# A change to a kernel

A Trainium2 kernel in raw Bass. Each change is traced through the code before it is run; then its result is given, and at the end why.

## The inputs

From the reference program:

~~~python
kernel_name = 'mk_audio_tower_d1_tok_audfeat512_r4_ef332b'
~~~

The reference program's inputs, by name, type and shape:

~~~text
x: float32 [8, 375, 23]
L0_tok_W: float32 [128, 115]
L0_tok_b: float32 [128]
L0_attn_ln_g: float32 [128]
L0_attn_ln_b: float32 [128]
L0_attn_w_qkv: float32 [128, 1536]
L0_attn_w_out: float32 [512, 128]
L0_attn_b_out: float32 [128]
L0_attn_w_res: float32 [8, 1, 33, 1]
L0_ffn_positions: float32 [128, 128]
L0_ffn_scales: float32 [128]
L0_ffn_value_weight: float32 [128, 128, 128]
L0_ffn_out_W: float32 [128, 128]
L0_ffn_out_b: float32 [128]
~~~

## The kernel

This version passes the check below. Parts that the changes do not touch are left out, as marked.

~~~python
from contextlib import ExitStack
import concourse.bass as bass
from concourse import mybir
F32 = mybir.dt.float32
F32R = mybir.dt.float32r
ALU = mybir.AluOpType
ACT = mybir.ActivationFunctionType
AX_X = mybir.AxisListType.X
RMAX = bass.bass_isa.ReduceOp.max
P = 128
B, T, CTX, DIN = 8, 371, 5, 23
KW = CTX * DIN
HEADS, DH, M = 8, 64, 64
PAIRS = HEADS // 2
HM = HEADS * M
PM = PAIRS * M
NP = 384
PAD = NP - T
L = NP // M
TPB = NP // P
TILES = B * TPB
TAPS = 33
HALF = TAPS // 2
CW = P + TAPS - 1
WPAD = P - 1 + TAPS + P - 1
ITERS = 6
EPS = 1e-5
GRP = 4
CHUNKS = P // GRP
YBANKS = 6
SCALE = DH ** -0.5
ZR = 4
DCH = CHUNKS // 2
def audio_tower(nc, xt, tok_wt, tok_b, ln_g, ln_b, w_qkv, w_qk_t, w_out, b_out, w_res, pos_t,
                scales, vw, out_wt, out_b, ident_in, out):
    with ExitStack() as ctx:
        def sb(name, shape, dt=F32, at=ctx):
            return at.enter_context(nc.sbuf_tensor(name, shape, dt))
        def sem(name):
            return ctx.enter_context(nc.semaphore(name))
        bank = [ctx.enter_context(nc.psum_tensor(f"bank{i}", [P, 512], F32)) for i in range(8)]
        ident = sb("ident", [P, P])
# ... lines 43 to 66 left out
        crc = sb("crc", [P, 2])
# ... lines 68 to 71 left out
        ARENA = 30600
# ... lines 73 to 88 left out
        cursor = [0]
        def take(*dims):
            n = 1
            for d in dims:
                n *= d
            at = cursor[0]
            cursor[0] += n
            assert cursor[0] <= ARENA, cursor[0]
            v = arena[:, at:at + n]
            if len(dims) == 2:
                v = v.rearrange("p (a b) -> p a b", b=dims[1])
            elif len(dims) == 3:
                v = v.rearrange("p (a b c) -> p a b c", b=dims[1], c=dims[2])
            elif len(dims) == 4:
                v = v.rearrange("p (a b c d) -> p a b c d", b=dims[1], c=dims[2], d=dims[3])
            return v
        wv = take(HM)
        wo = take(PAIRS, P)
        toe = take(HEADS, CW)
        yT = take(B, NP)
        Aq = take(B, HEADS, M)
        Bk = take(B, HEADS, M)
        ztt = take(B, PM)
        zn = take(B, PM)
        mark = cursor[0] - B * PM
        xaT = take(B, PM)
        after_x = cursor[0]
        xa = take(B, PM)
        hT = take(B, NP)
        win = take(B, T)
        cursor[0] -= B * T
        xin = take(TILES, P)
        ylT = take(B * M)
        wqk = take(2 * HM)
        wqkT = take(2 * PAIRS, P)
        klT = zn.rearrange("p b c -> p (b c)").rearrange("p (a m) -> p a m", m=B * M)
        qlT = hT.rearrange("p b t -> p (b t)")[:, 0:PAIRS * B * M].rearrange("p (a m) -> p a m", m=B * M)
        yn = hT.rearrange("p b (i c) -> p b i c", c=P)
        cursor[0] = after_x
        S = take(B, PM)
        T1 = take(B, PM)
        T2 = take(B, PM)
        T3 = take(B, PM)
        eyes = take(3, M)
        cursor[0] = mark
        yTb = take(2, NP)
        Ab = take(2, HM)
        Bb = take(2, HM)
        ztb = take(2, PM)
        e1 = take(TPB, HEADS, M)
        a1T = take(PAIRS, NP)
        e3 = take(PAIRS, NP)
        e3T = take(TPB, PAIRS, P)
        vb = take(TPB, HM)
        resT = take(PAIRS, NP)
# ... lines 144 to 147 left out
        s1 = take(TPB, HEADS)
        rr1 = take(TPB, HEADS)
        m3 = take(PAIRS)
        s3 = take(PAIRS)
        rr3 = take(PAIRS)
        def half(x):
            return slice(64 * (x % 2), 64 * (x % 2) + 64)
        s = {n: sem(n) for n in """ld_x ld_id ld_vec ld_attn ld_ffn ld_v
        tok_mm relu_done bn_step bn_root hn_done hT_mm h_copied ln_step ln_root
        xin_done yn_done h_plus y_mm y_evac pads_zero yl_done
        qk_mm qk_evac fold_mm fold_evac sim2_mm sm2_step xa_exp xa_done xaT_mm xaT_evac
        cmax_step cmax_all z0_done const_done
        S_mm S_done T1_done T2_mm T2_done T3_mm T3_done z_mm z_done
        staged sim1_mm v_mm sim3_mm conv_mm e3T_mm uT_mm a1T_mm uw_mm gw_mm out1_mm
        s1_sub s1_norm e1_exp e3_max e3_exp v_evac conv_evac e3T_evac uT_evac rr3_done a1_norm a1T_evac
        uw_evac gw_evac h1_done
        p2_in p2_mm p2_done f_stat f_root u_done u_mm uT_done u2_done d_mm d2_step d_root f_step f_exp fs_step a_done hb_done waits_passed
        vhi_done vlo_done xhi_done xlo_done ast_done pad_tile y_done_f acc_step zact_done accp_step
        o_sum_done oT_mm oT_evac o_mm fin_done stored0 stored1 stored2""".split()}
        def need(eng, name, value):
            if not isinstance(value, int) or value > 0:
                eng.wait_ge(s[name], value)
        def linker(eng, name):
            count = [0]
            def link(ins):
                count[0] += 1
                ins.then_inc(s[name], 1)
                eng.wait_ge(s[name], count[0])
            return link
        def rounds(eng, n, body):
            body(0)
            with eng.Fori(1, n) as i:
                body(i)
        reach = [(max(0, P * i - HALF), min(NP, P * i + P + HALF), P * i - HALF) for i in range(TPB)]
        block = ctx.enter_context(nc.Block())
        @block.sync
        def _(sp):
            for i in range(CTX):
                sp.dma_start(win[i * DIN:(i + 1) * DIN], xt[:, :, i:i + T]).then_inc(s["ld_x"], 16)
            sp.dma_start(tokW[:], tok_wt).then_inc(s["ld_x"], 16)
            sp.dma_start(vec[:, 0:1], tok_b).then_inc(s["ld_vec"], 16)
            sp.dma_start(ident[:], ident_in).then_inc(s["ld_id"], 16)
            sp.dma_start(vec[:, 1:2], ln_g).then_inc(s["ld_vec"], 16)
            sp.dma_start(vec[:, 2:3], ln_b).then_inc(s["ld_vec"], 16)
            sp.dma_start(bout[:], b_out.partition_broadcast(P)).then_inc(s["ld_vec"], 16)
            sp.dma_start(posT[:], pos_t).then_inc(s["ld_ffn"], 16)
# ... lines 194 to 196 left out
            sp.wait_ge(s["tok_mm"], B)
            sp.dma_start(wqk, w_qkv[:, 0:2 * HM]).then_inc(s["ld_attn"], 16)
            sp.dma_start(wqkT, w_qk_t).then_inc(s["ld_attn"], 16)
            sp.dma_start(wv, w_qkv[:, 2 * HM:3 * HM]).then_inc(s["ld_attn"], 16)
            sp.dma_start(wo, w_out.rearrange("(a p) n -> p a n", p=P)).then_inc(s["ld_attn"], 16)
            sp.dma_start(toe, w_res).then_inc(s["ld_attn"], 16)
# ... lines 203 to 216 left out
        def _(pe):
            def settle():
                pe.sem_inc(s["waits_passed"], 1)
            pe.wait_ge(s["ld_x"], 16 * (CTX + 1))
            for b in range(B):
                pe.matmul(bank[b][:, 0:T], tokW[:], win[0:KW, b, :], start=True, stop=True).then_inc(s["tok_mm"], 1)
            pe.wait_ge(s["relu_done"], 1)
            pe.wait_ge(s["p2_in"], 3)
            pe.matmul(bank[0][:, 0:P], ones[:], possq[:], start=True, stop=True).then_inc(s["p2_mm"], 1)
            pe.wait_ge(s["ld_id"], 16)
            pe.wait_ge(s["p2_done"], 1)
# ... lines 228 to 240 left out
            for k in range(2 * PAIRS):
                pe.wait_ge(s["y_evac"], k + 1)
                pe.matmul(bank[k][:], wqk[:, k * P:(k + 1) * P], ylT, start=True, stop=True).then_inc(s["qk_mm"], 1)
            pe.wait_ge(s["qk_evac"], 2 * PAIRS)
            for b in range(B):
# ... lines 246 to 254 left out
                    mm = pe.matmul(bank[b][r, p * M:(p + 1) * M], xa[r, b, p * M:(p + 1) * M],
                                   ident[r, r], start=True, stop=True)
                mm.then_inc(s["xaT_mm"], 1)
            for k in range(2 * HEADS):
                hd = k % HEADS
                r, p = half(hd), hd // 2
                pe.wait_ge(s["xaT_evac"], k + 1 if k < B else B)
                if k >= 8:
                    pe.wait_ge(s["fold_evac"], k - 7)
                src, w0 = (klT, 0) if k < HEADS else (qlT, PAIRS)
                pe.matmul(bank[k % 8][:], wqkT[r, w0 + p, :], src[r, p, :], start=True, stop=True)\
                    .then_inc(s["fold_mm"], 1)
            def pinv(it):
                for b in range(B):
                    if isinstance(it, int):
                        pe.wait_ge(s["fold_evac"], B + b + 1)
                        pe.wait_ge(s["z0_done"], 1)
                    need(pe, "z_done", it * B + (b + 1 - B))
                    settle()
                    for hd in range(HEADS):
                        r, c = half(hd), slice(hd // 2 * M, hd // 2 * M + M)
                        mm = pe.matmul(bank[b][r, c], xaT[r, b, c], zn[r, b, c], start=True, stop=True)
                    mm.then_inc(s["S_mm"], 1)
                for b in range(B):
                    pe.wait_ge(s["T1_done"], it * B + (b + 1))
                    settle()
                    for hd in range(HEADS):
                        r, c = half(hd), slice(hd // 2 * M, hd // 2 * M + M)
                        mm = pe.matmul(bank[b][r, c], S[r, b, c], T1[r, b, c], start=True, stop=True)
                    mm.then_inc(s["T2_mm"], 1)
                for b in range(B):
                    pe.wait_ge(s["T2_done"], it * B + (b + 1))
                    settle()
                    for hd in range(HEADS):
                        r, c = half(hd), slice(hd // 2 * M, hd // 2 * M + M)
                        mm = pe.matmul(bank[b][r, c], S[r, b, c], T2[r, b, c], start=True, stop=True)
                    mm.then_inc(s["T3_mm"], 1)
                for b in range(B):
                    pe.wait_ge(s["T3_done"], it * B + (b + 1))
                    settle()
                    for hd in range(HEADS):
                        r, c = half(hd), slice(hd // 2 * M, hd // 2 * M + M)
                        ct = slice(PM + hd // 2 * M, PM + hd // 2 * M + M)
                        pe.matmul(bank[b][r, c], ztt[r, b, c], T3[r, b, c], start=True, stop=True)
                        mm = pe.matmul(bank[b][r, ct], T3[r, b, c], ztt[r, b, c], start=True, stop=True)
                    mm.then_inc(s["z_mm"], 1)
            rounds(pe, ITERS, pinv)
            pe.wait_ge(s["z_done"], ITERS * B)
            def attend(b, par):
                pe.wait_ge(s["staged"], b + 1)
                for i in range(TPB):
                    need(pe, "a1T_evac", TPB * b + (i + 1 - TPB))
                    pe.matmul(bank[i][:], yTb[:, par, i * P:(i + 1) * P], Ab[:, par, :],
                              start=True, stop=True).then_inc(s["sim1_mm"], 1)
                need(pe, "conv_evac", PAIRS * b)
                need(pe, "uT_evac", 2 * b)
                need(pe, "uw_evac", b)
                for i in range(TPB):
                    pe.matmul(bank[3 + i][:], yTb[:, par, i * P:(i + 1) * P], wv, start=True, stop=True)\
                        .then_inc(s["v_mm"], 1)
                need(pe, "gw_evac", b)
                need(pe, "h1_done", b)
                for p in range(PAIRS):
                    if p >= 2:
                        pe.wait_ge(s["e3_exp"], PAIRS * b + (p - 1))
                    pe.matmul(bank[6 + p % 2][:, 0:NP], Bb[:, par, p * P:(p + 1) * P], yTb[:, par, :],
                              start=True, stop=True).then_inc(s["sim3_mm"], 1)
                for p in range(PAIRS):
                    if p == 3:
# ... lines 324 to 348 left out
                def a1_transposed(i):
                    pe.wait_ge(s["a1_norm"], TPB * b + (i + 1))
                    for p in range(PAIRS):
                        t = pe.transpose(bank[i][:, p * P:(p + 1) * P],
                                         e1[:, i, 2 * p:2 * p + 2, :].rearrange("p a m -> p (a m)"), ident[:])
                    t.then_inc(s["a1T_mm"], 1)
# ... lines 355 to 382 left out
            def two(it):
                for par in range(2):
                    attend(2 * it + par, par)
# ... lines 386 to 400 left out
            def tile_products(it, k):
# ... lines 402 to 405 left out
                for c in range(CHUNKS):
# ... lines 407 to 416 left out
                    pe.matmul(bk[:], xhi[:, k, :], v_lo[:, n, :], start=False, stop=False)
                    pe.matmul(bk[:], xlo[:, k, :], v_hi[:, n, :], start=False, stop=True).then_inc(s["y_done_f"], 1)
                    if c == 12 and not first:
                        turn_out(tau - 1, (k - 1) % TPB)
                    if c == 18 and not first:
                        project_out(tau - 1)
            def turn_out(tau, k):
                pe.wait_ge(s["o_sum_done"], tau + 1)
                need(pe, "oT_evac", tau)
                pe.transpose(bank[6][:, 0:P], o_sum[:, k, :], ident[:]).then_inc(s["oT_mm"], 1)
            def project_out(tau):
                pe.wait_ge(s["oT_evac"], tau + 1)
                need(pe, "fin_done", tau)
                pe.matmul(bank[7][:, 0:P], oT[:], outWT[:], start=True, stop=True).then_inc(s["o_mm"], 1)
            def three(it):
                for k in range(TPB):
                    tile_products(it, k)
# ... lines 434 to 437 left out
        def _(act):
            act.wait_ge(s["ld_vec"], 16 * 4)
            for b in range(B):
                act.wait_ge(s["tok_mm"], b + 1)
                act.activation(hT[:, b, PAD:NP], bank[b][:, 0:T], ACT.Relu, bias=vec[:, 0:1]).then_inc(s["relu_done"], 1)
            act.wait_ge(s["bn_step"], B + 2)
            act.activation(bnr[:, 1:2], bnr[:, 0:1], ACT.Sqrt).then_inc(s["bn_root"], 1)
            for b in range(B):
                act.wait_ge(s["hT_mm"], b + 1)
                act.activation(h[:, TPB * b:TPB * (b + 1), :].rearrange("p i c -> p (i c)"), bank[b][:, 0:NP],
                               ACT.Copy).then_inc(s["h_copied"], 1)
            act.wait_ge(s["ln_step"], 1)
            act.activation(sq[:], tsm[:], ACT.Sqrt).then_inc(s["ln_root"], 1)
            act.wait_ge(s["ln_step"], 5)
            act.activation(sq[:], tsm[:], ACT.Sqrt).then_inc(s["ln_root"], 1)
            for b in range(B):
                act.wait_ge(s["y_mm"], b + 1)
                act.activation(yT[:, b, PAD:NP], bank[b][:, PAD:NP], ACT.Identity, bias=vec[:, 2:3],
                               scale=vec[:, 1:2]).then_inc(s["y_evac"], 1)
            for k in range(2 * PAIRS):
                act.wait_ge(s["qk_mm"], k + 1)
                dst, scale = (qlT[:, k, :], SCALE / L) if k < PAIRS else (klT[:, k - PAIRS, :], 1.0 / L)
                act.activation(dst, bank[k][:], ACT.Copy, scale=scale).then_inc(s["qk_evac"], 1)
            for b in range(B):
                act.wait_ge(s["sm2_step"], 2 * (b + 1))
                act.activation(xa[:, b, :], xa[:, b, :], ACT.Exp).then_inc(s["xa_exp"], 1)
            for b in range(B):
                act.wait_ge(s["xaT_mm"], b + 1)
                act.activation(xaT[:, b, :], bank[b][:, 0:PM], ACT.Copy).then_inc(s["xaT_evac"], 1)
            for k in range(2 * HEADS):
                act.wait_ge(s["fold_mm"], k + 1)
                dst, scale = (Aq, SCALE) if k < HEADS else (Bk, 1.0)
                act.activation(dst[:, :, k % HEADS, :], bank[k % 8][:].rearrange("p (b m) -> p b m", m=M),
                               ACT.Copy, scale=scale).then_inc(s["fold_evac"], 1)
            def pinv(it):
                for b in range(B):
                    act.wait_ge(s["S_mm"], it * B + (b + 1))
                    act.activation(S[:, b, :], bank[b][:, 0:PM], ACT.Copy).then_inc(s["S_done"], 1)
                for b in range(B):
                    act.wait_ge(s["z_mm"], it * B + (b + 1))
                    act.activation(zn[:, b, :], bank[b][:, 0:PM], ACT.Copy)
                    act.activation(ztt[:, b, :], bank[b][:, PM:2 * PM], ACT.Copy).then_inc(s["z_done"], 1)
            act.wait_ge(s["z0_done"], 1)
            rounds(act, ITERS, pinv)
            def attend(b, par):
                for i in range(TPB):
                    act.wait_ge(s["v_mm"], TPB * b + (i + 1))
                    act.activation(vb[:, i, :], bank[3 + i][:], ACT.Copy).then_inc(s["v_evac"], 1)
                for i in range(TPB):
                    act.wait_ge(s["s1_sub"], 2 * TPB * b + (2 * i + 2))
                    act.activation(e1[:, i], e1[:, i], ACT.Exp).then_inc(s["e1_exp"], 1)
                for p in range(PAIRS):
                    act.wait_ge(s["e3_max"], PAIRS * b + (p + 1))
                    act.activation(e3[:, p, :], bank[6 + p % 2][:, 0:NP], ACT.Exp, bias=m3[:, p:p + 1],
                                   accum_out=s3[:, p:p + 1]).then_inc(s["e3_exp"], 1)
                for p in range(PAIRS):
                    act.wait_ge(s["conv_mm"], PAIRS * b + (p + 1))
                    act.activation(resT[:, p, :], bank[3 + p % 3][:, 0:NP], ACT.Copy).then_inc(s["conv_evac"], 1)
                for i in range(TPB):
                    if i == 2:
                        act.wait_ge(s["gw_mm"], b + 1)
                        act.activation(gw.rearrange("p a c -> p (a c)"), bank[6][:], ACT.Copy).then_inc(s["gw_evac"], 1)
                    act.wait_ge(s["a1T_mm"], TPB * b + (i + 1))
                    act.activation(a1T[:, :, i * P:(i + 1) * P], bank[i][:].rearrange("p (a t) -> p a t", t=P),
                                   ACT.Copy).then_inc(s["a1T_evac"], 1)
            def two(it):
                for par in range(2):
                    attend(2 * it + par, par)
# ... lines 506 to 509 left out
            for b in range(B):
# ... lines 511 to 517 left out
                act.activation(uT[:, TPB * b:TPB * (b + 1), :].rearrange("p i c -> p (i c)"), bank[b % 2][:, 0:NP],
                               ACT.Copy).then_inc(s["uT_done"], 1)
            for b in range(B):
                act.wait_ge(s["d2_step"], 2 * (b + 1))
# ... lines 522 to 530 left out
            def stage(tau, k):
                act.activation(xhi[:, k, :], uT[:, bass.ds(tau, 1), :].rearrange("p a c -> p (a c)"), ACT.Copy)\
                    .then_inc(s["xhi_done"], 1)
            stage(0, 0)
            for c in range(CHUNKS):
                n = slice(GRP * c, GRP * c + GRP)
                act.activation(v_hi[:, n, :], v_raw[:, n, :], ACT.Copy).then_inc(s["vhi_done"], 1)
            def weigh(it, k):
                tau = TPB * it + k
                act.wait_ge(s["ast_done"], tau + 1)
                for m in range(DCH):
# ... lines 542 to 544 left out
                    for j in range(GRP):
                        n = GRP * c + j
                        ins = act.activation(zring[:, m % ZR, j * P:(j + 1) * P],
                                             bank[(2 * k + c) % YBANKS][:, j * P:(j + 1) * P], ACT.Copy,
                                             scale=a_st[:, k, n:n + 1])
                    ins.then_inc(s["zact_done"], 1)
                    if m == 7 and not (isinstance(it, int) and k == 0):
                        turn_out(tau - 1)
# ... lines 553 to 555 left out
            def turn_out(tau):
                act.wait_ge(s["oT_mm"], tau + 1)
                need(act, "o_mm", tau)
                act.activation(oT[:], bank[6][:, 0:P], ACT.Copy).then_inc(s["oT_evac"], 1)
            def three(it):
                for k in range(TPB):
                    weigh(it, k)
# ... lines 563 to 565 left out
        def _(pool):
            pool.memset(hT[:, :, 0:PAD], 0.0).then_inc(s["const_done"], 1)
            pool.memset(yT[:, :, 0:PAD], 0.0).then_inc(s["pads_zero"], 1)
            pool.memset(ones[:], 1.0).then_inc(s["p2_in"], 1)
            pool.wait_ge(s["ld_vec"], 16 * 4)
            for b in range(B):
                pool.wait_ge(s["yn_done"], TPB * (b + 1))
                blk = slice(TPB * b, TPB * (b + 1))
                pool.tensor_tensor(h[:, blk, :], h[:, blk, :], xin[:, blk, :], ALU.add).then_inc(s["h_plus"], 1)
                pool.wait_ge(s["h_plus"], 2 * b + 1)
                pool.tensor_tensor(h[:, blk, :], h[:, blk, :], bout[:, None, :].to_broadcast([P, TPB, P]), ALU.add)\
                    .then_inc(s["h_plus"], 1)
            pool.wait_ge(s["cmax_step"], 4)
            pool.partition_all_reduce(cmxa[:], cmx[:], P, RMAX).then_inc(s["cmax_all"], 1)
            pool.wait_ge(s["fold_mm"], 2 * HEADS)
            pool.wait_ge(s["z0_done"], 1)
            for j, value in enumerate((7.0, 15.0, 3.25)):
                for r in (half(0), half(1)):
                    ins = pool.tensor_scalar(eyes[r, j, :], ident[r, r], value, None, ALU.mult)
            ins.then_inc(s["const_done"], 1)
            def stage(b, par):
                need(pool, "out1_mm", b - 1)
                one = bass.ds(b, 1)
                pool.tensor_copy(yTb[:, par:par + 1, :], yT[:, one, :])
                pool.tensor_copy(Ab[:, par:par + 1, :], Aq[:, one].rearrange("p a h m -> p a (h m)"))
                pool.tensor_copy(Bb[:, par:par + 1, :], Bk[:, one].rearrange("p a h m -> p a (h m)"))
                pool.tensor_copy(ztb[:, par:par + 1, :], ztt[:, one, :]).then_inc(s["staged"], 1)
            def attend(b, par):
                stage(b, par)
                for i in range(TPB):
                    pool.wait_ge(s["s1_norm"], 2 * TPB * b + (2 * i + 2))
                    pool.tensor_tensor(e1[:, i], e1[:, i], rr1[:, i, :, None].to_broadcast([P, HEADS, M]), ALU.mult)\
                        .then_inc(s["a1_norm"], 1)
            def two(it):
                for par in range(2):
                    attend(2 * it + par, par)
            pool.wait_ge(s["z_done"], ITERS * B)
            rounds(pool, B // 2, two)
            pool.wait_ge(s["out1_mm"], B)
            pool.wait_ge(s["h1_done"], B)
            pool.memset(uT[:, TILES, :], 0.0)
            pool.memset(at_all[:, TILES, :], 0.0).then_inc(s["pad_tile"], 1)
            pool.wait_ge(s["pad_tile"], 1)
            def stage_a(tau, k):
                pool.tensor_copy(a_st[:, k, :], at_all[:, bass.ds(tau, 1), :].rearrange("p a c -> p (a c)"))\
                    .then_inc(s["ast_done"], 1)
            def add_up(it, k):
                tau = TPB * it + k
                part = acc[:, k, 8:12, :].rearrange("p j c -> p (j c)")
                need(pool, "o_sum_done", tau - 2)
                for m in range(1, DCH):
# ... lines 617 to 619 left out
                    else:
                        pool.wait_ge(s["accp_step"], (DCH - 1) * tau + (m - 1))
                        ins = pool.tensor_tensor(part, part, zring[:, m % ZR, :], ALU.add)
                    ins.then_inc(s["accp_step"], 1)
                    if m == 8:
                        need(pool, "acc_step", DCH * (tau - 1))
# ... lines 626 to 629 left out
            def three(it):
                for k in range(TPB):
                    add_up(it, k)
            rounds(pool, B, three)
        @block.vector
        def _(dve):
            dve.wait_ge(s["ld_ffn"], 16 * 4)
            dve.tensor_scalar(posT2[:], posT[:], -2.0, None, ALU.mult).then_inc(s["p2_in"], 1)
            dve.tensor_tensor(possq[:], posT[:], posT[:], ALU.mult).then_inc(s["p2_in"], 1)
            dve.wait_ge(s["const_done"], 1)
            bn = linker(dve, "bn_step")
            for b in range(B):
                dve.wait_ge(s["relu_done"], b + 1)
                dve.bn_stats(bnst[:, b, :], hT[:, b, PAD:NP]).then_inc(s["bn_step"], 1)
            dve.wait_ge(s["bn_step"], B)
            dve.bn_aggr(bnmv[:], bnst[:].rearrange("p b k -> p (b k)")).then_inc(s["bn_step"], 1)
            dve.wait_ge(s["bn_step"], B + 1)
            dve.tensor_scalar(bnr[:, 0:1], bnmv[:, 1:2], EPS, None, ALU.add).then_inc(s["bn_step"], 1)
            dve.wait_ge(s["p2_mm"], 1)
            dve.tensor_copy(p2row[:], bank[0][:, 0:P]).then_inc(s["p2_done"], 1)
# ... lines 650 to 652 left out
            for b in range(B):
                dve.tensor_scalar(hT[:, b, PAD:NP], hT[:, b, PAD:NP], bnmv[:, 0:1], bnr[:, 0:1],
                                  ALU.subtract, ALU.mult).then_inc(s["hn_done"], 1)
            for b in range(B):
                dve.wait_ge(s["h_copied"], b + 1)
                for i in range(TPB):
                    t = TPB * b + i
                    ins = dve.bn_stats(st6[:, t, :], h[:, t, :])
            ins.then_inc(s["xin_done"], 1)
            dve.wait_ge(s["xin_done"], 1)
            for t in range(TILES):
                ins = dve.bn_aggr(mv[:, t, :], st6[:, t, :])
            ins.then_inc(s["xin_done"], 1)
            dve.wait_ge(s["xin_done"], 2)
            ln = linker(dve, "ln_step")
# ... lines 668 to 675 left out
            for b in range(B):
                for i in range(TPB):
                    t = TPB * b + i
                    ins = dve.tensor_scalar(xin[:, t, :], h[:, t, :], mv[:, t, 0:1], r0[:, t:t + 1],
                                            ALU.subtract, ALU.mult)
                ins.then_inc(s["xin_done"], 1)
            dve.wait_ge(s["hT_mm"], B)
            for b in range(B):
# ... lines 684 to 689 left out
            for b in range(B):
                dve.wait_ge(s["y_evac"], b + 1)
                dve.tensor_reduce(ylT[:, b * M:(b + 1) * M], yT[:, b, :].rearrange("p (m l) -> p m l", l=L),
                                  AX_X, ALU.add).then_inc(s["yl_done"], 1)
            sm = linker(dve, "sm2_step")
            for b in range(B):
# ... lines 696 to 707 left out
                dve.tensor_tensor(blk, blk, tot[:, :, None].to_broadcast([P, PAIRS, M]), ALU.mult)\
                    .then_inc(s["xa_done"], 1)
            dve.wait_ge(s["xa_done"], B)
            cm = linker(dve, "cmax_step")
            cm(dve.tensor_reduce(rsx[:, 0, :], xa.rearrange("p b (a m) -> p (b a) m", m=M), AX_X, ALU.add))
            dve.wait_ge(s["xaT_evac"], B)
            cm(dve.tensor_reduce(rsx[:, 1, :], xaT.rearrange("p b (a m) -> p (b a) m", m=M), AX_X, ALU.add))
            cm(dve.tensor_reduce(cmx[:], rsx[:], AX_X, ALU.max))
            cm(dve.tensor_copy(crc[:], cmx[:]))
            dve.wait_ge(s["cmax_all"], 1)
            cm(dve.tensor_tensor(crc[:, 0:1], cmxa[:, 0:1], cmxa[:, 1:2], ALU.mult))
            cm(dve.reciprocal(crc[:, 1:2], crc[:, 0:1]))
            dve.wait_ge(s["fold_mm"], 2 * HEADS)
            dve.tensor_scalar(zn, xaT, crc[:, 1:2], None, ALU.mult)
            dve.tensor_scalar(ztt, xa, crc[:, 1:2], None, ALU.mult).then_inc(s["z0_done"], 1)
            def times_eye(j):
                return eyes[:, j, None, :].to_broadcast([P, PAIRS, M])
            def by_pair(x):
                return x.rearrange("p (a m) -> p a m", m=M)
            def pinv(it):
                for b in range(B):
                    dve.wait_ge(s["S_done"], it * B + (b + 1))
                    dve.tensor_tensor(by_pair(T1[:, b, :]), times_eye(0), by_pair(S[:, b, :]), ALU.subtract)\
                        .then_inc(s["T1_done"], 1)
                for b in range(B):
                    dve.wait_ge(s["T2_mm"], it * B + (b + 1))
                    dve.tensor_tensor(by_pair(T2[:, b, :]), times_eye(1), by_pair(bank[b][:, 0:PM]), ALU.subtract)\
                        .then_inc(s["T2_done"], 1)
                for b in range(B):
                    dve.wait_ge(s["T3_mm"], it * B + (b + 1))
                    dve.scalar_tensor_tensor(by_pair(T3[:, b, :]), by_pair(bank[b][:, 0:PM]), -0.25, times_eye(2),
                                             ALU.mult, ALU.add).then_inc(s["T3_done"], 1)
            dve.wait_ge(s["const_done"], 2)
            rounds(dve, ITERS, pinv)
            def attend(b, par):
                for i in range(TPB):
                    sims = bank[i][:].rearrange("p (a m) -> p a m", m=M)
                    dve.wait_ge(s["sim1_mm"], TPB * b + (i + 1))
                    dve.tensor_reduce(m1[:, i, :], sims, AX_X, ALU.max).then_inc(s["s1_sub"], 1)
                    dve.wait_ge(s["s1_sub"], 2 * TPB * b + (2 * i + 1))
                    dve.tensor_tensor(e1[:, i], sims, m1[:, i, :, None].to_broadcast([P, HEADS, M]), ALU.subtract)\
                        .then_inc(s["s1_sub"], 1)
                for p in range(PAIRS):
                    dve.wait_ge(s["sim3_mm"], PAIRS * b + (p + 1))
                    dve.tensor_reduce(m3[:, p:p + 1], bank[6 + p % 2][:, 0:NP], AX_X, ALU.max, negate=True)\
                        .then_inc(s["e3_max"], 1)
                for i in range(TPB):
                    dve.wait_ge(s["e1_exp"], TPB * b + (i + 1))
                    dve.tensor_reduce(s1[:, i, :], e1[:, i], AX_X, ALU.add).then_inc(s["s1_norm"], 1)
                    dve.wait_ge(s["s1_norm"], 2 * TPB * b + (2 * i + 1))
                    dve.reciprocal(rr1[:, i, :], s1[:, i, :]).then_inc(s["s1_norm"], 1)
                dve.wait_ge(s["e3_exp"], PAIRS * b + PAIRS)
                dve.reciprocal(rr3, s3).then_inc(s["rr3_done"], 1)
                for p in range(PAIRS):
                    dve.wait_ge(s["e3T_mm"], PAIRS * b + (p + 1))
                    dve.tensor_copy(e3T[:, :, p, :], bank[6 + p % 2][:, 0:NP].rearrange("p (i m) -> p i m", m=P))\
                        .then_inc(s["e3T_evac"], 1)
                dve.wait_ge(s["uT_mm"], b + 1)
                for x in range(2):
                    dve.tensor_copy(uTb[half(x), :, :],
                                    bank[4][half(x), :].rearrange("p (a m) -> p a m", m=P)[:, :, x * M:(x + 1) * M])\
                        .then_inc(s["uT_evac"], 1)
                dve.wait_ge(s["uw_mm"], b + 1)
                dve.wait_ge(s["rr3_done"], b + 1)
                dve.tensor_tensor(uw, bank[5][:].rearrange("p (a c) -> p a c", c=P),
                                  rr3[:, :, None].to_broadcast([P, PAIRS, P]), ALU.mult).then_inc(s["uw_evac"], 1)
                dve.wait_ge(s["out1_mm"], b + 1)
                blk = h[:, bass.ds(TPB * b, TPB), :]
                dve.tensor_tensor(blk, blk, bank[7][:, 0:NP].rearrange("p (i c) -> p i c", c=P), ALU.add)\
                    .then_inc(s["h1_done"], 1)
            def two(it):
                for par in range(2):
                    attend(2 * it + par, par)
            dve.wait_ge(s["h_plus"], 2 * B)
            rounds(dve, B // 2, two)
            def squared_distance(b):
                for i in range(TPB):
                    t = TPB * b + i
                    dve.wait_ge(s["d_mm"], b + 1)
                    dve.wait_ge(s["u2_done"], t + 1)
                    ins = dve.scalar_tensor_tensor(at_all[:, t, :], bank[2 + b % 2][:, i * P:(i + 1) * P],
                                                   u2[:, t:t + 1], p2row[:], ALU.add, ALU.add)
                ins.then_inc(s["d2_step"], 1)
                dve.wait_ge(s["d2_step"], 2 * b + 1)
                blk = at_all[:, TPB * b:TPB * (b + 1), :]
                dve.tensor_scalar(blk, blk, 0.0, None, ALU.max).then_inc(s["d2_step"], 1)
            dve.wait_ge(s["h1_done"], B)
            for t in range(TILES):
# ... lines 796 to 800 left out
            fst(ins)
            dve.tensor_scalar(tsm[:], mv[:, :, 1], EPS, None, ALU.add).then_inc(s["f_stat"], 1)
            dve.wait_ge(s["f_root"], 1)
            fst(dve.reciprocal(r0[:], sq[:]))
            for b in range(B):
                need(dve, "u_mm", b - 1)
                need(dve, "u2_done", TPB * (b - 1))
                for i in range(TPB):
                    t = TPB * b + i
                    ins = dve.tensor_scalar(usc[:, b % 2, i, :], h[:, t, :], mv[:, t, 0:1], r0[:, t:t + 1],
                                            ALU.subtract, ALU.mult)
                ins.then_inc(s["u_done"], 1)
                if b > 0:
                    squared_distance(b - 1)
# ... lines 815 to 836 left out
            def stage(tau, k):
                dve.wait_ge(s["xhi_done"], tau + 1)
                dve.tensor_tensor(xlo[:, k, :], uT[:, bass.ds(tau, 1), :].rearrange("p a c -> p (a c)"),
                                  xhi[:, k, :].bitcast(F32), ALU.subtract).then_inc(s["xlo_done"], 1)
            dve.wait_ge(s["pad_tile"], 1)
            stage(0, 0)
# ... lines 843 to 873 left out
            def sum_up(tau, k):
                dve.wait_ge(s["acc_step"], DCH * (tau + 1))
                dve.wait_ge(s["accp_step"], (DCH - 1) * (tau + 1))
                need(dve, "oT_mm", tau - 2)
                dve.tensor_reduce(o_sum[:, k, :], acc[:, k].rearrange("p j c -> p c j"), AX_X, ALU.add)\
                    .then_inc(s["o_sum_done"], 1)
            def finish(tau, k, it):
                dve.wait_ge(s["o_mm"], tau + 1)
                need(dve, f"stored{k}", 16 * it)
                dve.tensor_tensor(o_fin[:, k, :], bank[7][:, 0:P],
                                  h[:, bass.ds(tau, 1), :].rearrange("p a c -> p (a c)"), ALU.add)\
                    .then_inc(s["fin_done"], 1)
            def three(it):
                for k in range(TPB):
                    weigh(it, k)
# ... lines 889 to 891 left out
def kernel(**inputs):
# ... lines 893 to 921 left out
    args = {n: nc.dram_tensor(n, a.shape, F32, kind="ExternalInput").ap() for n, a in arrays.items()}
    args["out"] = nc.dram_tensor("out", (B, T, P), F32, kind="ExternalOutput").ap()
# ... lines 924 to 927 left out
~~~

## The check

Each version is built for the chip and then run in the instruction-level simulator with its race detector on. The run must end, and the outputs must be finite and agree with the reference within bounds. A version can fail by a data race, a semaphore race, a deadlock, NaN or inf, wrong values, a read of memory that it has not written, or a refusal by the build. The simulator fills memory that was never written with NaN and refuses most reads of bytes that still belong to an earlier tile. The race detector takes semaphore waits and drains, with what follows from them, as order. Queue order serves between TensorE's matmuls and transposes, except in the row-tile case below; on another engine it does not order a compute instruction's write after an earlier compute instruction's read, whatever the distance. It also counts as data races, when nothing orders them, two engines on one PSUM bank and 32-partition quadrant, reads included; two matmuls from different row tiles of one tiling mode into one bank and quadrant; and two Pool instructions in which different Q7 cores both read or both write the same 16 partitions, the cores being counted from each operand's start partition. A wait on an engine's compute instruction covers its earlier compute instructions. Most reads of SBUF or PSUM bytes last written under another tensor's name are refused, padding included.

## Change 1, to the kernel above

~~~diff
--- before.py
+++ after.py
@@ -108,27 +108,26 @@
         yT = take(B, NP)
         Aq = take(B, HEADS, M)
         Bk = take(B, HEADS, M)
-        ztt = take(B, PM)
-        zn = take(B, PM)
-        mark = cursor[0] - B * PM
         xaT = take(B, PM)
-        after_x = cursor[0]
+        ztt = xaT
+        mark = cursor[0]
         xa = take(B, PM)
+        klT = take(PAIRS, B * M)
+        wqk = take(2 * HM)
+        wqkT = take(2 * PAIRS, P)
         hT = take(B, NP)
+        cursor[0] += PAIRS * B * P - B * NP
         win = take(B, T)
         cursor[0] -= B * T
         xin = take(TILES, P)
         ylT = take(B * M)
-        wqk = take(2 * HM)
-        wqkT = take(2 * PAIRS, P)
-        klT = zn.rearrange("p b c -> p (b c)").rearrange("p (a m) -> p a m", m=B * M)
         qlT = hT.rearrange("p b t -> p (b t)")[:, 0:PAIRS * B * M].rearrange("p (a m) -> p a m", m=B * M)
         yn = hT.rearrange("p b (i c) -> p b i c", c=P)
-        cursor[0] = after_x
-        S = take(B, PM)
-        T1 = take(B, PM)
-        T2 = take(B, PM)
-        T3 = take(B, PM)
+        cursor[0] = mark
+        Tm = take(B, PM)
+        SZ = take(B, PAIRS, 2, M)
+        Sb = take(B, PAIRS, P)
+        Pb = take(B, PAIRS, P)
         eyes = take(3, M)
         cursor[0] = mark
         yTb = take(2, NP)
@@ -157,7 +156,7 @@
         xin_done yn_done h_plus y_mm y_evac pads_zero yl_done
         qk_mm qk_evac fold_mm fold_evac sim2_mm sm2_step xa_exp xa_done xaT_mm xaT_evac
         cmax_step cmax_all z0_done const_done
-        S_mm S_done T1_done T2_mm T2_done T3_mm T3_done z_mm z_done
+        S_mm S_done T1_done T2_mm T2_done P_mm P_done z_mm zt_done zt_odd zb_mm zb_done z_done
         staged sim1_mm v_mm sim3_mm conv_mm e3T_mm uT_mm a1T_mm uw_mm gw_mm out1_mm
         s1_sub s1_norm e1_exp e3_max e3_exp v_evac conv_evac e3T_evac uT_evac rr3_done a1_norm a1T_evac
         uw_evac gw_evac h1_done
@@ -178,6 +177,12 @@
             body(0)
             with eng.Fori(1, n) as i:
                 body(i)
+        def pinv_rounds(eng, body):
+            with eng.Fori(0, ITERS // 2 - 1) as j:
+                body(j, False)
+            body(ITERS // 2 - 1, True)
+        def by_pair(x):
+            return x.rearrange("p (a m) -> p a m", m=M)
         reach = [(max(0, P * i - HALF), min(NP, P * i + P + HALF), P * i - HALF) for i in range(TPB)]
         block = ctx.enter_context(nc.Block())
         @block.sync
@@ -264,42 +269,44 @@
                 src, w0 = (klT, 0) if k < HEADS else (qlT, PAIRS)
                 pe.matmul(bank[k % 8][:], wqkT[r, w0 + p, :], src[r, p, :], start=True, stop=True)\
                     .then_inc(s["fold_mm"], 1)
-            def pinv(it):
-                for b in range(B):
-                    if isinstance(it, int):
-                        pe.wait_ge(s["fold_evac"], B + b + 1)
-                        pe.wait_ge(s["z0_done"], 1)
-                    need(pe, "z_done", it * B + (b + 1 - B))
-                    settle()
-                    for hd in range(HEADS):
-                        r, c = half(hd), slice(hd // 2 * M, hd // 2 * M + M)
-                        mm = pe.matmul(bank[b][r, c], xaT[r, b, c], zn[r, b, c], start=True, stop=True)
-                    mm.then_inc(s["S_mm"], 1)
-                for b in range(B):
-                    pe.wait_ge(s["T1_done"], it * B + (b + 1))
-                    settle()
-                    for hd in range(HEADS):
-                        r, c = half(hd), slice(hd // 2 * M, hd // 2 * M + M)
-                        mm = pe.matmul(bank[b][r, c], S[r, b, c], T1[r, b, c], start=True, stop=True)
-                    mm.then_inc(s["T2_mm"], 1)
-                for b in range(B):
-                    pe.wait_ge(s["T2_done"], it * B + (b + 1))
-                    settle()
-                    for hd in range(HEADS):
-                        r, c = half(hd), slice(hd // 2 * M, hd // 2 * M + M)
-                        mm = pe.matmul(bank[b][r, c], S[r, b, c], T2[r, b, c], start=True, stop=True)
-                    mm.then_inc(s["T3_mm"], 1)
-                for b in range(B):
-                    pe.wait_ge(s["T3_done"], it * B + (b + 1))
-                    settle()
-                    for hd in range(HEADS):
-                        r, c = half(hd), slice(hd // 2 * M, hd // 2 * M + M)
-                        ct = slice(PM + hd // 2 * M, PM + hd // 2 * M + M)
-                        pe.matmul(bank[b][r, c], ztt[r, b, c], T3[r, b, c], start=True, stop=True)
-                        mm = pe.matmul(bank[b][r, ct], T3[r, b, c], ztt[r, b, c], start=True, stop=True)
-                    mm.then_inc(s["z_mm"], 1)
-            rounds(pe, ITERS, pinv)
-            pe.wait_ge(s["z_done"], ITERS * B)
+            def pair_products(b, left, right):
+                for p in range(PAIRS):
+                    mm = pe.matmul(bank[b][:, p * P:(p + 1) * P], left[:, b, p, :], right(p), start=True, stop=True)
+                return mm
+            def twice(x):
+                return x[:, None, :].to_broadcast([P, 2, M])
+            def polynomial(n):
+                for b in range(B):
+                    pe.wait_ge(s["S_done"], n * B + (b + 1))
+                    pe.wait_ge(s["T1_done"], n * B + (b + 1))
+                    pair_products(b, Sb, lambda p: twice(Tm[:, b, p * M:(p + 1) * M])).then_inc(s["T2_mm"], 1)
+                for b in range(B):
+                    pe.wait_ge(s["T2_done"], n * B + (b + 1))
+                    pair_products(b, Sb, lambda p: twice(Tm[:, b, p * M:(p + 1) * M])).then_inc(s["P_mm"], 1)
+            def pinv(j, last):
+                for b in range(B):
+                    pe.wait_ge(s["zb_done"], j * B + (b + 1))
+                    pair_products(b, Pb, lambda p: twice(xaT[:, b, p * M:(p + 1) * M])).then_inc(s["S_mm"], 1)
+                polynomial(2 * j)
+                for b in range(B):
+                    pe.wait_ge(s["P_done"], 2 * j * B + (b + 1))
+                    pair_products(b, Pb, lambda p: SZ[:, b, p].rearrange("p x m -> p (x m)")).then_inc(s["S_mm"], 1)
+                polynomial(2 * j + 1)
+                for b in range(B):
+                    pe.wait_ge(s["P_done"], (2 * j + 1) * B + (b + 1))
+                    pair_products(b, Pb, lambda p: twice(SZ[:, b, p, 1, :])).then_inc(s["z_mm"], 1)
+                if not last:
+                    for b in range(B):
+                        pe.wait_ge(s["zt_done"], j * B + (b + 1))
+                        pe.wait_ge(s["zt_odd"], j * B + (b + 1))
+                        for p in range(PAIRS):
+                            t = pe.transpose(bank[b][:, p * P:(p + 1) * P], Sb[:, b, p, :], ident[:])
+                        t.then_inc(s["zb_mm"], 1)
+            pe.wait_ge(s["fold_evac"], 2 * HEADS)
+            pe.wait_ge(s["z0_done"], 1)
+            pe.wait_ge(s["const_done"], 2)
+            pinv_rounds(pe, pinv)
+            pe.wait_ge(s["z_done"], B)
             def attend(b, par):
                 pe.wait_ge(s["staged"], b + 1)
                 for i in range(TPB):
@@ -469,16 +476,39 @@
                 dst, scale = (Aq, SCALE) if k < HEADS else (Bk, 1.0)
                 act.activation(dst[:, :, k % HEADS, :], bank[k % 8][:].rearrange("p (b m) -> p b m", m=M),
                                ACT.Copy, scale=scale).then_inc(s["fold_evac"], 1)
-            def pinv(it):
-                for b in range(B):
-                    act.wait_ge(s["S_mm"], it * B + (b + 1))
-                    act.activation(S[:, b, :], bank[b][:, 0:PM], ACT.Copy).then_inc(s["S_done"], 1)
-                for b in range(B):
-                    act.wait_ge(s["z_mm"], it * B + (b + 1))
-                    act.activation(zn[:, b, :], bank[b][:, 0:PM], ACT.Copy)
-                    act.activation(ztt[:, b, :], bank[b][:, PM:2 * PM], ACT.Copy).then_inc(s["z_done"], 1)
-            act.wait_ge(s["z0_done"], 1)
-            rounds(act, ITERS, pinv)
+            act.wait_ge(s["cmax_step"], 6)
+            for b in range(B):
+                ins = act.activation(SZ[:, b, :, 1, :], xa[:, b, :].rearrange("p (a m) -> p a m", m=M), ACT.Copy,
+                                     scale=crc[:, 1:2])
+            ins.then_inc(s["z0_done"], 1)
+            def evac_even(b, x):
+                return act.activation(x[half(0), b, :, 0:M],
+                                      bank[b][half(0), :].rearrange("p (a m) -> p a m", m=P)[:, :, 0:M], ACT.Copy)
+            def in_pairs(b):
+                return bank[b][:].rearrange("p (a x m) -> p a x m", x=2, m=M)
+            def pinv(j, last):
+                for b in range(B):
+                    act.wait_ge(s["S_mm"], 2 * j * B + (b + 1))
+                    evac_even(b, Sb)
+                    act.activation(SZ[:, b, :, 0, :], in_pairs(b)[:, :, 0, :], ACT.Copy).then_inc(s["S_done"], 1)
+                for b in range(B):
+                    act.wait_ge(s["S_mm"], (2 * j + 1) * B + (b + 1))
+                    evac_even(b, Sb)
+                    act.activation(SZ[:, b, :, 1, :], in_pairs(b)[:, :, 1, :], ACT.Copy).then_inc(s["S_done"], 1)
+                for b in range(B):
+                    act.wait_ge(s["z_mm"], j * B + (b + 1))
+                    if last:
+                        act.activation(by_pair(ztt[:, b, :]), in_pairs(b)[:, :, 1, :], ACT.Copy)\
+                            .then_inc(s["z_done"], 1)
+                    else:
+                        evac_even(b, Sb)
+                        act.activation(SZ[:, b, :, 1, :], in_pairs(b)[:, :, 1, :], ACT.Copy).then_inc(s["zt_done"], 1)
+                if not last:
+                    for b in range(B):
+                        act.wait_ge(s["zb_mm"], j * B + (b + 1))
+                        act.activation(Pb[:, b].rearrange("p a m -> p (a m)"), bank[b][:], ACT.Copy)\
+                            .then_inc(s["zb_done"], 1)
+            pinv_rounds(act, pinv)
             def attend(b, par):
                 for i in range(TPB):
                     act.wait_ge(s["v_mm"], TPB * b + (i + 1))
@@ -577,8 +607,12 @@
                     .then_inc(s["h_plus"], 1)
             pool.wait_ge(s["cmax_step"], 4)
             pool.partition_all_reduce(cmxa[:], cmx[:], P, RMAX).then_inc(s["cmax_all"], 1)
+            pool.wait_ge(s["qk_mm"], 2 * PAIRS)
+            for x in range(2):
+                ins = pool.memset(Pb[half(x), :, :, (1 - x) * M:(2 - x) * M], 0.0)
             pool.wait_ge(s["fold_mm"], 2 * HEADS)
-            pool.wait_ge(s["z0_done"], 1)
+            for x in range(2):
+                ins = pool.memset(Sb[half(x), :, :, (1 - x) * M:(2 - x) * M], 0.0)
             for j, value in enumerate((7.0, 15.0, 3.25)):
                 for r in (half(0), half(1)):
                     ins = pool.tensor_scalar(eyes[r, j, :], ident[r, r], value, None, ALU.mult)
@@ -599,7 +633,7 @@
             def two(it):
                 for par in range(2):
                     attend(2 * it + par, par)
-            pool.wait_ge(s["z_done"], ITERS * B)
+            pool.wait_ge(s["z_done"], B)
             rounds(pool, B // 2, two)
             pool.wait_ge(s["out1_mm"], B)
             pool.wait_ge(s["h1_done"], B)
@@ -717,28 +751,43 @@
             dve.wait_ge(s["cmax_all"], 1)
             cm(dve.tensor_tensor(crc[:, 0:1], cmxa[:, 0:1], cmxa[:, 1:2], ALU.mult))
             cm(dve.reciprocal(crc[:, 1:2], crc[:, 0:1]))
-            dve.wait_ge(s["fold_mm"], 2 * HEADS)
-            dve.tensor_scalar(zn, xaT, crc[:, 1:2], None, ALU.mult)
-            dve.tensor_scalar(ztt, xa, crc[:, 1:2], None, ALU.mult).then_inc(s["z0_done"], 1)
-            def times_eye(j):
-                return eyes[:, j, None, :].to_broadcast([P, PAIRS, M])
-            def by_pair(x):
-                return x.rearrange("p (a m) -> p a m", m=M)
-            def pinv(it):
-                for b in range(B):
-                    dve.wait_ge(s["S_done"], it * B + (b + 1))
-                    dve.tensor_tensor(by_pair(T1[:, b, :]), times_eye(0), by_pair(S[:, b, :]), ALU.subtract)\
+            dve.wait_ge(s["cmax_step"], 6)
+            for b in range(B):
+                for x in range(2):
+                    ins = dve.tensor_scalar(Pb[half(x), b, :, x * M:(x + 1) * M], by_pair(xaT[half(x), b, :]),
+                                            crc[half(x), 1:2], None, ALU.mult)
+                ins.then_inc(s["zb_done"], 1)
+            def times_eye(j, r=slice(0, P)):
+                return eyes[r, j, None, :].to_broadcast([r.stop - r.start, PAIRS, M])
+            def first_of(b, r=slice(0, P)):
+                return bank[b][r, :].rearrange("p (a m) -> p a m", m=P)[:, :, 0:M]
+            def odd_heads(b):
+                return dve.tensor_copy(Sb[half(1), b, :, M:P], first_of(b, half(1)))
+            def polynomial(n):
+                for b in range(B):
+                    dve.wait_ge(s["S_mm"], n * B + (b + 1))
+                    odd_heads(b)
+                    dve.tensor_tensor(by_pair(Tm[:, b, :]), times_eye(0), first_of(b), ALU.subtract)\
                         .then_inc(s["T1_done"], 1)
                 for b in range(B):
-                    dve.wait_ge(s["T2_mm"], it * B + (b + 1))
-                    dve.tensor_tensor(by_pair(T2[:, b, :]), times_eye(1), by_pair(bank[b][:, 0:PM]), ALU.subtract)\
+                    dve.wait_ge(s["T2_mm"], n * B + (b + 1))
+                    dve.tensor_tensor(by_pair(Tm[:, b, :]), times_eye(1), first_of(b), ALU.subtract)\
                         .then_inc(s["T2_done"], 1)
                 for b in range(B):
-                    dve.wait_ge(s["T3_mm"], it * B + (b + 1))
-                    dve.scalar_tensor_tensor(by_pair(T3[:, b, :]), by_pair(bank[b][:, 0:PM]), -0.25, times_eye(2),
-                                             ALU.mult, ALU.add).then_inc(s["T3_done"], 1)
+                    dve.wait_ge(s["P_mm"], n * B + (b + 1))
+                    for x in range(2):
+                        ins = dve.scalar_tensor_tensor(Pb[half(x), b, :, x * M:(x + 1) * M], first_of(b, half(x)),
+                                                       -0.25, times_eye(2, half(x)), ALU.mult, ALU.add)
+                    ins.then_inc(s["P_done"], 1)
+            def pinv(j, last):
+                polynomial(2 * j)
+                polynomial(2 * j + 1)
+                if not last:
+                    for b in range(B):
+                        dve.wait_ge(s["z_mm"], j * B + (b + 1))
+                        odd_heads(b).then_inc(s["zt_odd"], 1)
             dve.wait_ge(s["const_done"], 2)
-            rounds(dve, ITERS, pinv)
+            pinv_rounds(dve, pinv)
             def attend(b, par):
                 for i in range(TPB):
                     sims = bank[i][:].rearrange("p (a m) -> p a m", m=M)
~~~

### Trace

1. The hunks, in order.
- Arena: `ztt` aliases `xaT`; `zn`, `S`, `T1..T3` go; `klT` gets its own bytes; new `Tm`, `SZ`, `Sb`, `Pb` from `mark`; `eyes` moves.
- Semaphores: `T3_*` go; `P_mm P_done zt_done zt_odd zb_mm zb_done` are added.
- Helpers `pinv_rounds` (`Fori(0, 2)`, then `body(2, True)`) and `by_pair`.
- PE `pinv`: full 128-partition products into `bank[b][:, p*128:(p+1)*128]`, a broadcast moving operand `twice`, transposes of `Sb`; `settle()` calls go.
- ACT: seeds `SZ[..1..]` from `xa`; reads `bank[b]` after `S_mm`, `z_mm`, `zb_mm`.
- Pool: memsets of the off-diagonal halves of `Pb`, `Sb`; the `z0_done` wait goes.
- Pool: `z_done` target becomes `B`.
- DVE: seeds `Pb`; reads `bank[b]` after `S_mm`, `T2_mm`, `P_mm`, `z_mm`.

2. Arena in fp32 elements. wv 512, wo 512, toe 8×160 = 1280, yT 3072, Aq 4096, Bk 4096, xaT 2048 give `mark` = 15616. First layout: xa 15616–17664, klT –19712, wqk –20736, wqkT –21760, hT –24832, gap of 1024 to 25856, xin –28928, ylT –29440. Second layout: Tm 15616–17664, SZ –21760, Sb –25856, Pb –29952, eyes –30144. Both are under `ARENA = 30600`. The attend layout started at 7×512/… in the old code: 13568 + 2048 + 2048 − 2048 = 15616, the same `mark`, so it does not grow.

3. Aliases: Tm over xa; SZ over klT, wqk, wqkT; Sb over hT (qlT, yn) and the gap; Pb over win/xin and ylT. All are views of one `arena` tensor, so no foreign tensor name is involved.

4. Are the Pool memsets of `Pb` behind the last readers of xin, win, ylT? Pool waits `qk_mm >= 8`, which covers the matmuls reading `ylT`; `win` was read by the earlier `tok_mm` matmuls. Pool's own reads of `xin` precede, and Pool had waited `h_plus` up to 15 (b = 7); the xin read for b = 7 is increment 15. DVE readers of `xin` lie before `cmax_step` 4, which Pool waits for. Covered. `Sb` memsets follow `fold_mm >= 16`, the last reader of `qlT`. `eyes` at 29952 overlaps nothing of the first layout. The memsets span 64 partitions from 0 or 64, with the same start per region; the two memsets in a row write different partitions.

5. Is the ACT seed of `SZ` safe? It overwrites klT, wqk, wqkT bytes; ACT has passed `fold_mm >= 16` in the fold loop, and `cmax_step >= 6` gives `crc[:, 1:2]` (six `cm` links: reduce, reduce, max, copy, mult, reciprocal). `Tm` overwrites `xa` only after `S_mm`, and PE waits `z0_done >= 1` first, so the ACT reads of `xa` are done. The DVE seed of `Pb` writes diagonal blocks; its overlap with `ylT` is ordered by `xaT_evac`, which follows PE instructions later than `qk_mm`. PE reads `Pb` after `const_done >= 2`, whose increment sits on Pool's last `eyes` instruction. Closed.

6. Counts. `zb_done`: 8 from the DVE seed, then 8 per non-last round from ACT. PE waits j×8 + b + 1: j = 0 gives 1..8, j = 1 gives 9..16, j = 2 gives 17..24. ACT increments follow `zb_mm`, far after the seed, so the two producers do not mix. `S_mm` rises 16 per round; DVE `polynomial(n)` waits n×8 + b + 1 for n = 0..5, ACT the same values. `z_mm` 8 per round, `z_done` 8 in the last only. `P_done` 8 per polynomial, waited at 2j×8 + b + 1 and (2j+1)×8 + b + 1. Every wait has its increment; no cycle appears.

7. Who reads `bank[b]` after `S_mm`? In the passing code only ACT: `act.wait_ge(s["S_mm"], ...)`, and DVE then read the SBUF copy behind `dve.wait_ge(s["S_done"], ...)`. The change removes that DVE wait. Now, for j = 0, b = 0:
- ACT: `act.wait_ge(s["S_mm"], 2 * j * B + (b + 1))` = 1, then `evac_even(0, Sb)` reads `bank[0]` partitions 0–63, then `in_pairs(b)[:, :, 0, :]` reads `bank[0]` partitions 0–127.
- DVE: `dve.wait_ge(s["S_mm"], n * B + (b + 1))` = 1, then `odd_heads(0)` reads `bank[0]` partitions 64–127, then the `tensor_tensor` reads `first_of(b)`, partitions 0–127.

8. Does anything order the two? ACT between its `z0_done` increment and these reads waits only on `S_mm`; the values come from PE. DVE waits `const_done >= 2` (Pool) and `S_mm`. DVE's `pinv` has no wait on `S_done`, and ACT's has none on `T1_done`; only PE waits on both, afterwards. `evac_even` against `odd_heads` alone is quadrants 0–1 against 2–3 and would be clean, but the second instruction on each engine spans all four quadrants. The Trainium skill, "PSUM — Partial Sum Buffer", states that two engines on one bank and quadrant collide, a ScalarE read against a VectorE read included, whatever the columns. The check counts the same pair as a data race. Both engines are released by the same semaphore value, so the pair is unordered on every schedule.

9. The pattern repeats at `S_mm` = 9 (second polynomial), at 33 + b in the last round, and at `z_mm`: ACT's `in_pairs(b)[:, :, 1, :]` reads partitions 0–127 while `odd_heads(b)` reads 64–127 of the same bank, both released by `z_mm >= j*8 + b + 1`.

10. Remaining places. All new matmuls use 128 rows, so no row-tile conflict arises in `pinv`, and each has `start=True, stop=True` into its own 128 columns. The `twice` operand has a step of 0 in a later dim of the moving input; the Trainium skill does not say whether the build accepts that, so a refusal before the run is possible but not shown. The `scalar_tensor_tensor` has one PSUM input and one SBUF input at the same start partition. DVE's rewrite of `Tm` follows `T2_mm`, and its write of `Pb` follows `P_mm`, which is later on PE than the `S_mm` readers of `Pb`. The last ACT write to `ztt` (= `xaT`) follows `z_mm` of round 2, after the last PE read of `xaT`. Parts of `attend` are left out and are not judged.

11. Weighing. Space, counts and aliasing close. The ACT and DVE reads of `bank[0]` at `S_mm` = 1 are unordered on every schedule and come in the first round, before any numeric effect on the outputs. A build refusal of the broadcast operand is only possible. The forecast is a PSUM bank conflict reported as a data race.

Verdict before the run: it fails with a data race (chance of passing: 4 in 100).

### Result

The version failed with a data race.

~~~text
RaceCondition: Serialization hazard (Pool instruction with Q7 core 4 writing SBUF partitions 64-79 then Pool instruction with Q7 core 0 writing SBUF partitions 64-79): the earlier instruction is Pool instruction #26 and engine Pool is only synchronized with Pool instructions through #23 when the current instruction issues; two Q7 cores both reading, or both writing, the same 16 SBUF partitions at the same time can corrupt data and hang the Pool engine (seen on trn2 hardware). Make the Pool engine wait for the earlier instruction's completion before it issues the current one.
Earlier instruction:
I-4365 :  PL PartitionAllReduce wait:S[cmax_step]>=4 out=[dt.float32@cmxa_set:[[2, 128], [1, 2]]] in=[dt.float32@cmx_set:[[2, 128], [1, 2]]] isa_opcode=240 verify=True op_name=PartitionAllReduce _channels=128 _reduce_op=ReduceOp.max  update:S[cmax_all]++1
Current instruction:
I-4368 :  PL Memset out=[dt.float32@arena_set+1984256:[[30600, 64], [128, 32], [1, 64]]] mode=Const constant=0 
~~~

## Trying a fix

The message sets `partition_all_reduce` against a `Pb` memset. Offset 1984256 is 64 × 30600 + 25856: the `x = 1` memset, starting at partition 64, so core 0 writes partitions 64-79, which core 4 writes in the all-reduce (#26). Between them Pool waits only for `qk_mm`, whose matmuls come before it; synchronization reaches #23. Change 1 put half-partition memsets there and dropped Pool's `z0_done` wait, which also ordered `eyes`. A wait for `cmax_all >= 1` before the memsets must supply this; it covers `Sb` and `eyes` too. Separately, steps 7 to 9 hold: ACT and DVE read one bank and quadrant unordered after `S_mm` and `z_mm`. DVE needs `S_done` and `zt_done` instead, since these follow ACT's last read of each bank.

~~~diff
--- before.py
+++ after.py
@@ -608,4 +608,5 @@
             pool.wait_ge(s["cmax_step"], 4)
             pool.partition_all_reduce(cmxa[:], cmx[:], P, RMAX).then_inc(s["cmax_all"], 1)
+            pool.wait_ge(s["cmax_all"], 1)
             pool.wait_ge(s["qk_mm"], 2 * PAIRS)
             for x in range(2):
@@ -766,5 +767,5 @@
             def polynomial(n):
                 for b in range(B):
-                    dve.wait_ge(s["S_mm"], n * B + (b + 1))
+                    dve.wait_ge(s["S_done"], n * B + (b + 1))
                     odd_heads(b)
                     dve.tensor_tensor(by_pair(Tm[:, b, :]), times_eye(0), first_of(b), ALU.subtract)\
@@ -785,5 +786,5 @@
                 if not last:
                     for b in range(B):
-                        dve.wait_ge(s["z_mm"], j * B + (b + 1))
+                        dve.wait_ge(s["zt_done"], j * B + (b + 1))
                         odd_heads(b).then_inc(s["zt_odd"], 1)
             dve.wait_ge(s["const_done"], 2)
~~~

The all-reduce has finished before any half-partition Pool write, and the later half instructions keep one core per partition. `S_done` rises by 8 per polynomial and `zt_done` by 8 per non-last round, so both counts fit; ACT needs nothing from DVE before raising them, so no cycle arises. PE still waits for both engines before it reuses a bank. The remaining risk is another hidden race or a numeric fault in the new iteration, or a conflict with left-out lines. Chance of passing: 85 in 100.

The patched version passed the check.

The run confirms that the patched version passes; it was not run on a chip. `cmax_all` cures the Pool fault. The two DVE waits were not tested alone, so no run shows them to be needed; they give up the overlap of `evac_even` with `odd_heads`. The forecast's "ACT needs nothing from DVE before raising them" is false: through PE, the first `S_done` increments need DVE's seed of `Pb` (`zb_done`), and later `S_done` and every `zt_done` need DVE's earlier `P_done`. That still makes no cycle.

## Why change 1 failed

The rule comes from the check: two Q7 cores must not both read, or both write, the same 16 partitions unordered, whatever the tensors. The Trainium skill, "GPSIMD Engine Reference", agrees that consecutive Pool instructions are no barrier, and the message says that the overlap can corrupt data and hang the Pool engine, as seen on trn2 hardware. Before the change `z0_done` protected the `eyes` writes, since DVE raised it after waiting on `cmax_all`; at its old place it would not have covered the `Pb` memset.

The trace in hindsight. The outcome was forecast from a wrong cause. Steps 7 and 8 decided it with an ACT and DVE read of `bank[0]`; that pair is unordered in the code, but the run stopped on Pool, and no run reported it. Step 11 is false in "a PSUM bank conflict reported as a data race": the report is of two Pool instructions. Step 4 compared the memsets with each other and never with `partition_all_reduce`. Step 1 noted that the `z0_done` wait goes, and no step followed it up. Step 4's "DVE readers of `xin`" rested partly on left-out lines. Step 10's doubt is settled: the build accepts `twice`, which the patched version keeps.

To carry over. When a Pool instruction is added or moved, compare the start partitions of its operands with those of earlier Pool instructions. Where different starts make different Q7 cores both read, or both write, the same 16 partitions, as with starts 0 and 64 here, check for a wait that covers the earlier one's completion, even on different tensors. When a Pool wait is removed, list which earlier Pool instructions it covered through other engines.
